# A change to a kernel

A Trainium2 kernel in raw Bass for eight cores. Each change is traced through the code before it is run; then its result is given, and at the end why.

## The inputs

From the reference program:

~~~python
kernel_name = 'mk_early_fusion_d2_tok_img768_r4_0912c6'
~~~

The reference program's inputs, by name, type and shape, before any split over the cores:

~~~text
x: float32 [32, 3, 64, 64]
txt: float32 [32, 77, 192]
L0_tok_W: float32 [192, 768]
L0_tok_b: float32 [192]
L0_attn_qkv_weight: float32 [576, 192]
L0_attn_qkv_bias: float32 [576]
L0_attn_proj_weight: float32 [192, 192]
L0_attn_proj_bias: float32 [192]
L0_ffn_gate_w: float32 [8, 192]
L0_ffn_shared_gate: float32 [2, 768, 192]
L0_ffn_shared_up: float32 [2, 768, 192]
L0_ffn_shared_down: float32 [2, 192, 768]
L0_ffn_routed_gate: float32 [8, 768, 192]
L0_ffn_routed_up: float32 [8, 768, 192]
L0_ffn_routed_down: float32 [8, 192, 768]
L1_attn_W_in: float32 [192, 1548]
L1_attn_conv_w: float32 [4, 1548]
L1_attn_theta_raw: float32 [1, 1, 12, 64, 1]
L1_attn_w_int_raw: float32 [1, 1, 6, 2, 64, 1]
L1_attn_decay_slopes: float32 [12]
L1_attn_score_scale: float32 [12]
L1_attn_score_bias: float32 [12]
L1_attn_phase_scale: float32 [12]
L1_attn_gated_norm_weight: float32 [1536]
L1_attn_W_readout: float32 [12, 128, 384]
L1_attn_W_gate: float32 [192, 1536]
L1_attn_W_out: float32 [2304, 192]
L1_ffn_ln1_g: float32 [192]
L1_ffn_ln1_b: float32 [192]
L1_ffn_qkv_w: float32 [576, 192]
L1_ffn_proj_w: float32 [192, 192]
L1_ffn_proj_b: float32 [192]
L1_ffn_ln2_g: float32 [192]
L1_ffn_ln2_b: float32 [192]
L1_ffn_gate_w: float32 [8, 192]
L1_ffn_gate_b: float32 [8]
L1_ffn_w1: float32 [8, 768, 192]
L1_ffn_b1: float32 [8, 768]
L1_ffn_w2: float32 [8, 192, 768]
L1_ffn_b2: float32 [8, 192]
~~~

## The kernel

This version passes the check below. Parts that the changes do not touch are left out, as marked.

~~~python
from contextlib import ExitStack, contextmanager
import numpy as np
import concourse.bass as bass
from concourse import mybir
F32 = mybir.dt.float32
BF16 = mybir.dt.bfloat16
I32 = mybir.dt.int32
ALU = mybir.AluOpType
ACT = mybir.ActivationFunctionType
X = mybir.AxisListType.X
NCORES = 8
BALL, NP_, NTXT, D = 32, 16, 77, 192
B = BALL // NCORES
L = NP_ + NTXT
T = B * L
TP = 124
TPG = 3
SPG = 4
GT = TP * TPG
G = T // GT
NTILE = T // TP
# ... lines 22 to 24 left out
HID, NE = 768, 8
IC = HID // 128
assert GT == SPG * L and G * GT == T and G == 1
class Core:
    def __init__(self, nc, ctx):
# ... lines 30 to 33 left out
        self.x0 = self.sb(ctx, "x0", [128, T])
        self.x1 = self.sb(ctx, "x1", [128, T])
# ... lines 36 to 39 left out
        self.eps6 = self.sb(ctx, "eps6", [128, 1])
        self.kbd = self.sb(ctx, "kbd", [128, HEADS // 4, SPG, 4, L])
        self.vo = self.sb(ctx, "vo", [L, SPG, HEADS, HD + 1])
        self.PS = ctx.enter_context(nc.psum_tensor("PS", [128, 8, 512], F32))
    def sb(self, ctx, name, shape, dt=F32):
        return ctx.enter_context(self.nc.sbuf_tensor(name, shape, dt))
# ... lines 46 to 58 left out
TTP = BALL * NTXT // NTT
# ... lines 60 to 62 left out
    at = first
# ... lines 64 to 89 left out
        rs_ready = k.sem(ctx, "em_rs_ready")
# ... lines 91 to 94 left out
        cut = NTT // 2
# ... lines 96 to 187 left out
def layernorm(k, tag, src, keep=None, gain=None, loads=None, add=None):
# ... lines 189 to 199 left out
        rs_ready = k.sem(ctx, tag + "rs_ready")
# ... lines 201 to 268 left out
        for dst, src in self.loads:
            sp.dma_start(dst, src).then_inc(self.w_in, 16)
def attention(k, tag, resid, aw, smooth=False, sync_work=None, pool_work=None):
    nc = k.nc
    NC = HEADS // 4
# ... lines 274 to 276 left out
    VA = HD + 1
    RING = 4
    with k.phase() as ctx:
        w0, w1, p0, p1 = aw.w0, aw.w1, aw.p0, aw.p1
        kbd, vo = k.kbd, k.vo
        qT = k.sb(ctx, tag + "qT", [128, NC, GT])
        P = k.sb(ctx, tag + "P", [L, RING, 4, L])
        PT = k.sb(ctx, tag + "PT", [L, RING, 4, L])
# ... lines 285 to 295 left out
        SB, KB, TB, TO, OB = (0, 1, 2), (3, 4, 5), (4, 5), 3, (6, 7)
        def after(e, sem, count):
            if count > 0:
                e.wait_ge(s[sem], count)
# ... lines 300 to 309 left out
        with nc.Block() as block:
# ... lines 311 to 440 left out
            def _(pe):
                ready(pe)
                def q_or_k(half, c):
                    wc = slice((half * NC + c) * 128, (half * NC + c + 1) * 128)
# ... lines 445 to 460 left out
                def turn(n):
# ... lines 462 to 466 left out
                    for j in range(4):
                        ins = pe.transpose(k.PS[0:L, TB[n % 2], j * L:(j + 1) * L], P[:, n % RING, j, :], k.ident[0:L, 0:L])
                    ins.then_inc(s["p_turned"], 1)
                def weigh(n):
# ... lines 471 to 474 left out
                    for j in range(4):
                        hd = 4 * c + j
                        ins = pe.matmul(result_of(u)[:, hd * VA:(hd + 1) * VA], PT[:, n % RING, j, :], vo[:, u, hd, :],
# ... lines 478 to 515 left out
class ExpertBuffers:
    def __init__(self, k, ctx, tag, up, down, n_up, gate, gate_b=None):
# ... lines 518 to 529 left out
        self.gate, self.gate_b = gate, gate_b
# ... lines 531 to 543 left out
        for dst, src in ((self.f0[:, h, :], self.up[e, 0:128, :]),
                         (self.f1[0:D1, h, :], self.up[e, 128:D, :]),
                         (self.f1[D1:2 * D1, h, :], self.up[e, 128:D, :]),
                         (self.fd[:, h, :].rearrange("p (c n) -> p c n", n=D),
                          self.down[e].rearrange("(c p) n -> p c n", p=128))):
            sp.dma_start(dst, src).then_inc(self.w_in[h], 16)
    def high(self, full, h, cols):
        return full[:, h, cols].bitcast(BF16)[:, 1::2]
    def low(self, po, e):
# ... lines 553 to 560 left out
class Router:
# ... lines 562 to 591 left out
    def logits(self, pe):
        k, eb = self.k, self.eb
        pe.wait_ge(eb.gate_in, 16 * eb.n_gate)
        for t in range(NTILE):
# ... lines 596 to 598 left out
            ins = pe.matmul(y, k.x1[0:D1, c], eb.g1[:, :], start=False, stop=True)
# ... lines 600 to 624 left out
    def after(self, v, ins):
        self.done += 1
        ins.then_inc(self.step, 1)
        v.wait_ge(self.step, self.done)
    def shift(self, v):
        k, eb, lg = self.k, self.eb, self.lg
        for e in range(NE):
            ins = v.memset(self.rank[:, :, e], float(NE - e))
# ... lines 633 to 676 left out
def experts(k, tag, cw, n_exp, eb, gated, on_softmax, b1=None, b2=None, sync_more=None, pool_more=None):
# ... lines 678 to 680 left out
    NB = 3
# ... lines 682 to 690 left out
    with k.phase() as ctx:
# ... lines 692 to 705 left out
        def after(e, sem, count):
            if count > 0:
                e.wait_ge(sem, count)
        with nc.Block() as block:
# ... lines 710 to 726 left out
            def _(pe):
                def first(e, c):
# ... lines 729 to 739 left out
                    for q in range(NQ):
# ... lines 741 to 747 left out
                        ins = pe.matmul(y, rl[:, h, w], xr[:, :], start=False, stop=True)
                    ins.then_inc(up_mm, 1)
                def second(e, c):
# ... lines 751 to 757 left out
                    for j in range(TPG):
# ... lines 759 to 764 left out
                        ins = pe.matmul(y, lo[:, c % NB, t], dh, start=False, stop=(c == IC - 1 and j != 0))
# ... lines 766 to 780 left out
            def _(act):
# ... lines 782 to 785 left out
                for e in range(n_exp):
                    for c in range(IC):
# ... lines 788 to 792 left out
                        else:
                            act.activation(up_bank(n), up_bank(n), ACT.Gelu,
                                           bias=b1s[:, e * IC + c:e * IC + c + 1]).then_inc(hf_ready, 1)
# ... lines 796 to 801 left out
            def _(v):
                def add(e, j):
# ... lines 804 to 833 left out
KH, KQ, HH = 12, 6, 64
NKC = KH // 2
NQC = KQ // 2
NZ = 1 + NKC + 2 * NQC
KS = 4
EX = 3 * HH
# ... lines 840 to 843 left out
assert len(KV_AT) == NKC == 6 and len(Q_AT) == NQC and NZ == 13
def heads_of(c):
    return 4 * (c // 2) + c % 2, 4 * (c // 2) + 2 + c % 2
class MixerWeights:
    def __init__(self, k, ctx, tag, a):
        sb = lambda n, shape: k.sb(ctx, tag + n, shape)
        self.wi0 = sb("wi0", [128, NWI * 128])
# ... lines 851 to 857 stand in the diff
        self.nw = sb("nw", [128, KH])
        self.hp = sb("hp", [128, 8])
        self.tw = sb("tw", [128, L])
        self.ones = sb("ones", [128, L])
# ... lines 862 to 868 stand in the diff
                           (self.wg0[:, :], a["mm_wg"][0:128, :]), (self.wg1[:, :], a["mm_wg"][128:256, :])]
        self.loads = self.out_loads + self.in_loads + self.gate_loads
        self.w_in = nc_sem(k, tag + "w_in")
        self.small_in = nc_sem(k, tag + "small_in")
        self.readout_in = nc_sem(k, tag + "readout_in")
    def load_small(self, sp):
        for dst, src in self.small_loads:
            sp.dma_start(dst, src).then_inc(self.small_in, 16)
    def load_part(self, sp, part):
        for dst, src in (self.readout_loads, self.out_loads, self.in_loads, self.gate_loads)[part]:
# ... lines 879 to 892 stand in the diff
    s = {n: k.sem(ctx, "mm_" + n) for n in ("par_a", "par_v", "tw_a", "par_ready", "tw_ready")}
    def scalar(act):
        act.wait_ge(mw.small_in, 16 * len(mw.small_loads))
        act.activation(par[:, TH, :], par[:, TH, :], ACT.Sigmoid).then_inc(s["par_a"], 1)
        act.activation(par[:, PSA, :], par[:, PSC, :], ACT.Abs).then_inc(s["par_a"], 1)
        act.activation(par[:, STH, :], par[:, PSC, :], ACT.Sign).then_inc(s["par_a"], 1)
        act.activation(par[:, WINT, :], par[:, WINT, :], ACT.Exp).then_inc(s["par_a"], 1)
        act.activation(hp[:, 3:4], hp[:, 2:3], ACT.Abs).then_inc(s["tw_a"], 1)
        act.wait_ge(s["tw_a"], 1)
        act.activation(hp[:, 4:5], hp[:, 3:4], ACT.Exp, scale=-1.0).then_inc(s["tw_a"], 1)
        act.wait_ge(s["tw_a"], 2)
        act.activation(hp[:, 5:6], hp[:, 4:5], ACT.Ln, bias=1.0).then_inc(s["par_a"], 1)
        act.wait_ge(s["tw_ready"], 1)
        act.activation(tw[:, :], tw[:, :], ACT.Exp, scale=hp[:, 7:8]).then_inc(s["tw_a"], 1)
        act.wait_ge(s["par_ready"], 2)
# ... lines 908 to 913 stand in the diff
        v.scalar_tensor_tensor(hp[:, 6:7], hp[:, 2:3], 0.0, hp[:, 5:6], ALU.max, ALU.add).then_inc(s["par_v"], 1)
        v.wait_ge(s["par_v"], 3)
        v.reciprocal(par[:, TMP, :], par[:, TMP, :]).then_inc(s["par_v"], 1)
        v.tensor_scalar(hp[:, 7:8], hp[:, 6:7], -1.0, None, ALU.mult).then_inc(s["tw_ready"], 1)
        v.wait_ge(s["par_v"], 4)
        v.scalar_tensor_tensor(par[:, WINT, :], par[:, WINT, :], float(HH) ** -0.5, par[:, TMP, :], ALU.mult, ALU.mult).then_inc(s["par_v"], 1)
        v.scalar_tensor_tensor(par[:, NSTH, :], par[:, TH, :], -1.0, par[:, STH, :], ALU.mult, ALU.mult).then_inc(s["par_v"], 1)
        v.tensor_scalar(par[:, CBIAS, :], par[:, TH, :], -1.0, float(np.pi / 2), ALU.mult, ALU.add).then_inc(s["par_ready"], 1)
# ... lines 922 to 924 left out
def memory_mixer(k, tag, mw):
    nc = k.nc
    NWO = 3 * NKC
    LAST = NKC - 1
    with k.phase() as ctx:
        wi0, wi1, wg0, wg1, wr, wo, cwt = mw.wi0, mw.wi1, mw.wg0, mw.wg1, mw.wr, mw.wo, mw.cwt
        par, hp, tw, ones, mean = mw.par, mw.hp, mw.tw, mw.ones, mw.mean
# ... lines 932 to 965 stand in the diff
        def loaded(e):
            e.wait_ge(mw.w_in, 16 * len(mw.loads))
        with nc.Block() as block:
            @block.sync
            def _(sp):
                sp.dma_start(sel[:, :, :, :], mw.sel_dram).then_inc(s["sel_in"], 16)
            @block.tensor
# ... lines 973 to 979 stand in the diff
                            pe.matmul(conv_out(0), wi0[:, wc], k.x0[:, t], start=(q == 0), stop=False)
                            ins = pe.matmul(conv_out(0), wi1[:, wc], k.x1[:, t], start=False, stop=(q == SPG - 1))
                        ins.then_inc(s["z_mm"], 1)
                        return
# ... lines 984 to 1030 stand in the diff
                        ins = pe.matmul(k.PS[:, RB, j * TP:(j + 1) * TP], rs[0:TP, j:j + 1].to_broadcast([TP, 128]),
# ... lines 1032 to 1037 stand in the diff
                        t = slice(j * TP, (j + 1) * TP)
# ... lines 1039 to 1059 stand in the diff
            @block.scalar
            def _(act):
# ... lines 1062 to 1077 stand in the diff
                def softplus_end():
                    act.wait_ge(s["sp_a"], 2)
# ... lines 1080 to 1169 stand in the diff
            def _(v):
                loaded(v)
# ... lines 1172 to 1178 stand in the diff
                        ins = v.scalar_tensor_tensor(zs[:, :, q:L], ps[:, :, 0:L - q], cwt[:, m, KS - 1 - q:KS - q], zs[:, :, q:L],
# ... lines 1180 to 1186 stand in the diff
                    v.scalar_tensor_tensor(st[:, :], st[:, :], 0.0, sa[:, :], ALU.max, ALU.add).then_inc(s["sp_v"], 1)
                    v.wait_ge(s["sp_v"], 1)
                    v.tensor_tensor(st[:, :], st[:, :], tw[:, :], ALU.mult).then_inc(s["sp_v"], 1)
                    v.wait_ge(s["sp_v"], 2)
                    v.tensor_scalar(pw[:, :], st[:, :], 1e-4, 5000.0, ALU.max, ALU.min).then_inc(s["sp_v"], 1)
                    v.wait_ge(s["sp_v"], 3)
                    v.tensor_tensor_scan(pd[:, :], ones[:, :], pw[:, :], 0.0, ALU.mult, ALU.add).then_inc(s["den_v"], 1)
                    v.wait_ge(s["den_v"], 1)
                    v.tensor_scalar(pd[:, :], pd[:, :], 1e-4, None, ALU.max).then_inc(s["den_v"], 1)
                    v.wait_ge(s["den_v"], 2)
                    v.reciprocal(iv[:, :], pd[:, :]).then_inc(s["den_v"], 1)
                    v.wait_ge(s["den_v"], 3)
                    v.wait_ge(s["wk_set"], 1)
# ... lines 1200 to 1245 stand in the diff
                def values(c):
                    v.wait_ge(s["th_ready"], 2 * c + 1)
# ... lines 1248 to 1271 stand in the diff
                v.wait_ge(s["rt_ready"], 1)
                v.reciprocal(rs[0:TP, :], rt[0:TP, :]).then_inc(s["rs_ready"], 1)
                scaled(0)
                for c in range(NKC):
                    if c + 1 < NKC:
                        scaled(c + 1)
                    values(c)
                v.wait_ge(s["wo_mm"], NWO)
                for j in range(TPG):
                    h = k.H[:, j * D:(j + 1) * D]
# ... lines 1282 to 1304 stand in the diff
        mw = MixerWeights(k, ctx, "mm_", a)
        with ExitStack() as part:
            eb = ExpertBuffers(k, part, "ex1_", a["ex1_up"], a["ex1_down"], 2 * HID, a["rt1_gate"])
            cw = k.sb(part, "cw1", [TP, NTILE * (NE + 2)])
            aw = AttentionWeights(k, part, "at1_", a["at1_w"], a["at1_proj"])
# ... lines 1310 to 1351 left out
def layout(x):
# ... lines 1353 to 1360 left out
    def full(w, last=None):
        rows = np.zeros((256,) + w.shape[1:], w.dtype)
        rows[0:D] = w
        if last is not None:
            rows[D] = last
        return rows
# ... lines 1367 to 1376 left out
    gate = np.concatenate([x["L0_ffn_routed_gate"], x["L0_ffn_shared_gate"]])
# ... lines 1378 to 1393 left out
    for q in range(SPG):
        each[:, q, q, 0:KH] = w[:, 0, 0:KH]
    a["mm_wi"] = full(np.concatenate([each.reshape(D, SPG * 128), w[:, 1:].reshape(D, (NZ - 1) * 128)], axis=1))
    w = chunks(x["L1_attn_conv_w"])
    w[:, 0] = np.tile(w[:, 0, 0:32], (1, SPG))
    a["mm_cw"] = w.transpose(2, 1, 0)
    ph = np.repeat(x["L1_attn_phase_scale"], HH)
    a["mm_par"] = np.stack([x["L1_attn_theta_raw"].reshape(-1)[pair], x["L1_attn_w_int_raw"].reshape(-1)[pair],
                            ph[pair]]).transpose(2, 0, 1)
# ... lines 1403 to 1415 stand in the diff
    a["mm_wo"] = np.concatenate([by_chunk[:, :, :128], rest], axis=1).reshape(3 * NKC, 128, D).transpose(1, 0, 2)
    a["c_sel"] = np.zeros((128, NKC, SPG, 128), np.float32)
    for c in range(NKC):
        for i, h in enumerate(heads_of(c)):
            for q in range(SPG):
                a["c_sel"][32 * q + h, c, q, HH * i:HH * i + HH] = 1
    a["c_dist"] = np.tile((MAXLEN - 1 - np.arange(L)).astype(np.float32), (128, 1))
# ... lines 1423 to 1430 left out
    half = NTILE
# ... lines 1432 to 1440 left out
def kernel(**inputs):
# ... lines 1442 to 1445 left out
    for core in range(NCORES):
        order = np.roll(np.arange(BALL), -core * B)
# ... lines 1448 to 1455 left out
~~~

## The check

Each version is built for the chip and then run in the instruction-level simulator with its race detector on. The run must end, and the outputs must be finite and agree with the reference within bounds. A version can fail by a data race, a semaphore race, a deadlock, NaN or inf, wrong values, a read of memory that it has not written, or a refusal by the build. The simulator fills memory that was never written with NaN and refuses most reads of bytes that still belong to an earlier tile. The race detector takes semaphore waits and drains, with what follows from them, as order. Queue order serves between TensorE's matmuls and transposes, except in the row-tile case below; on another engine it does not order a compute instruction's write after an earlier compute instruction's read, whatever the distance. It also counts as data races, when nothing orders them, two engines on one PSUM bank and 32-partition quadrant, reads included; two matmuls from different row tiles of one tiling mode into one bank and quadrant; and two Pool instructions in which different Q7 cores both read or both write the same 16 partitions, the cores being counted from each operand's start partition. A wait on an engine's compute instruction covers its earlier compute instructions. Most reads of SBUF or PSUM bytes last written under another tensor's name are refused, padding included.

## Change 1, to the kernel above

~~~diff
--- before.py
+++ after.py
@@ -851,7 +851,8 @@
         self.wi1 = sb("wi1", [128, NWI * 128])
         self.wg0 = sb("wg0", [128, KH * 128])
         self.wg1 = sb("wg1", [128, KH * 128])
-        self.wr = sb("wr", [128, KH, 2 * EX])
+        self.wr = sb("wr", [128, NKC, 2, 2 * EX])
+        self.half = sb("half", [128, 2])
         self.wo = sb("wo", [128, 3 * NKC, D])
         self.cwt = sb("cwt", [128, NZ, KS])
         self.par = sb("par", [128, 8, NKC])
@@ -862,7 +863,7 @@
         self.mean = sb("mean", [128, 1])
         self.sel_dram = a["c_sel"]
         self.small_loads = [(self.par[:, 0:3, :], a["mm_par"]), (self.hp[:, 0:3], a["mm_hp"]), (self.tw[:, :], a["c_dist"])]
-        self.readout_loads = [(self.nw[:, :], a["mm_nw"]), (self.wr[:, :, :], a["mm_wr"])]
+        self.readout_loads = [(self.nw[:, :], a["mm_nw"]), (self.wr[:, :, :, :], a["mm_wr"])]
         self.out_loads = [(self.wo[:, :, :], a["mm_wo"])]
         self.in_loads = [(self.wi0[:, :], a["mm_wi"][0:128, :]), (self.wi1[:, :], a["mm_wi"][128:256, :])]
         self.gate_loads = [(self.cwt[:, :, :], a["mm_cw"]),
@@ -879,14 +880,15 @@
             sp.dma_start(dst, src).then_inc(self.readout_in if part == 0 else self.w_in, 16)
     def scale(self, po):
         po.wait_ge(self.readout_in, 16 * len(self.readout_loads))
-        for hd in range(KH):
-            val, gate = ((0, 128), (320, 384)), ((128, 320),)
-            if hd % 4 < 2:
-                val, gate = ((0, 128), (256, 320)), ((128, 256), (320, 384))
-            for a, b in val:
-                po.tensor_scalar(self.wr[:, hd, a:b], self.wr[:, hd, a:b], self.nw[:, hd:hd + 1], 0.5, ALU.mult, ALU.mult)
-            for a, b in gate:
-                po.tensor_scalar(self.wr[:, hd, a:b], self.wr[:, hd, a:b], self.nw[:, hd:hd + 1], None, ALU.mult)
+        for c in range(NKC):
+            for part in range(2):
+                w = self.wr[:, c, part, :]
+                weight = self.nw[:, 2 * c + part:2 * c + part + 1]
+                po.tensor_scalar(w[:, 0:128], w[:, 0:128], weight, 0.5, ALU.mult, ALU.mult)
+                po.tensor_scalar(w[:, 128:256], w[:, 128:256], weight, None, ALU.mult)
+                for i in range(2):
+                    at = slice(256 + 64 * i, 320 + 64 * i)
+                    po.tensor_scalar(w[:, at], w[:, at], weight, self.half[:, i:i + 1], ALU.mult, ALU.mult)
 TH, WINT, PSC, TMP, PSA, STH, CBIAS, NSTH = range(8)
 def mixer_setup(k, ctx, mw):
     par, hp, tw = mw.par, mw.hp, mw.tw
@@ -908,6 +910,9 @@
     def vector(v):
         v.memset(mw.ones[:, :], 1.0)
         v.memset(mw.mean[:, :], 1.0 / (KH * 2 * HH))
+        for i in range(2):
+            v.memset(mw.half[64 * i:64 * i + 64, i:i + 1], 0.5)
+            v.memset(mw.half[64 * i:64 * i + 64, 1 - i:2 - i], 1.0)
         v.wait_ge(s["par_a"], 5)
         v.tensor_scalar(par[:, TH, :], par[:, TH, :], 2.999, 0.001, ALU.mult, ALU.add).then_inc(s["par_v"], 1)
         v.tensor_scalar(par[:, TMP, :], par[:, WINT, :], 1e-6, None, ALU.add).then_inc(s["par_v"], 1)
@@ -932,34 +937,46 @@
         sb = lambda n, *shape: k.sb(ctx, tag + n, [128, *shape])
         sel = sb("sel", NKC, SPG, 128)
         zz = sb("zz", NKC, 2, GT)
-        zq = sb("zq", NKC, GT)
+        zq = sb("zq", NQC, 2, GT)
         r = sb("r", NKC, GT)
         dd = sb("dd", NKC, GT)
         f = sb("f", 3, 2, GT)
         yg = sb("yg", NKC, 2, GT)
-        cs, ri = sb("cs", 2, 2, GT), sb("ri", 2, 2, GT)
+        cs = sb("cs", 2, 2, GT)
+        zw = sb("zw", 2, GT)
         ma, mb = sb("ma", 2, GT), sb("mb", 2, GT)
         sq = sb("sq", 2, 2, GT)
         z0, st, sa, pw, pd, iv = (sb(n, L) for n in ("z0", "st", "sa", "pw", "pd", "iv"))
         wk = sb("wk", 2, L)
         ms, rt, rs = (sb(n, NTILE) for n in ("ms", "rt", "rs"))
         yr, gr = dd, r
-        names = ("sel_in", "z_mm", "tap_a", "tap_v", "z_taken", "z_ready", "q_ready", "az_ready", "d_ready", "sp_a", "sp_ready",
-                 "sp_v", "den_v", "wk_set", "wk_ready", "r_a", "r_ready", "e_ready", "inv_ready", "bc_mm", "trig_ready",
-                 "csw_ready", "rot_ready", "run_v", "prod_ready", "f_ready", "g_mm", "g_ready", "h_ready", "sq_ready",
-                 "ssq_mm", "ms_ready", "rt_ready", "rs_ready", "rsb_mm", "ro_mm", "kept", "gs_ready", "th_ready", "y_ready", "wo_mm")
+        gt = k.kbd[:, :, :, :, :].rearrange("p c s j l -> p (c s j l)").rearrange("p (c i n) -> p c i n", c=NKC, i=2)
+        names = ("sel_in", "z_mm", "tap_a", "tap_v", "z_taken", "z0_ready", "z_ready", "q_ready", "n_ready", "az_ready", "d_ready",
+                 "sp_a", "sp_ready", "sp_v", "den_v", "wk_set", "wk_ready", "r_a", "r_ready", "e_ready", "inv_ready", "late_v",
+                 "late_ready", "w_mm", "rt_mm", "trig_ready", "zw_ready", "aw_ready", "rot_ready", "run_v", "prod_ready", "f_ready",
+                 "g_mm", "g_ready", "h_ready", "sq_ready", "ssq_mm", "ms_ready", "rt_ready", "rs_ready", "rsb_mm", "ro_mm", "kept",
+                 "gs_ready", "th_ready", "y_ready", "wo_mm")
         s = {n: k.sem(ctx, tag + n) for n in names}
-        CB = (0, 1, 6, 7, 0, 1, 6, 7, 0, 1, 0, 1, 0)
-        CBPREV = tuple(max((j for j in range(m) if CB[j] == CB[m]), default=-1) for m in range(NZ))
-        BC, GB, RO, SS, RB, OB = (2, 6), (4, 5), (0, 1), 4, 2, (4, 5)
+        ORDER = (1, 2, 3, 4, 5, 0, 6, 7, 8, 9, 10, 11, 12)
+        PLACE = {m: i for i, m in enumerate(ORDER)}
+        CB = (0, 1, 6, 7, 0, 1, 6, 7, 0, 1, 6, 7, 6)
+        CBPREV = tuple(max((j for j in range(i) if CB[j] == CB[i]), default=-1) for i in range(NZ))
+        GB = (4, 5, 4, 5, 4, 0, 1, 5, 4, 0, 1, 5)
+        GBPREV = tuple(max((j for j in range(g) if GB[j] == GB[g]), default=-1) for g in range(2 * NKC))
+        EARLY = 4
+        WB, RT, RO, SS, RB, OB = 2, 3, (0, 4), 7, 2, (4, 5)
         out_tile = lambda j: k.PS[0:TP, OB[j // 2], (j % 2) * D:(j % 2 + 1) * D]
-        conv_out = lambda m: k.PS[:, CB[m], 0:(L if m == 0 else GT)]
+        conv_out = lambda m: k.PS[:, CB[PLACE[m]], 0:(L if m == 0 else GT)]
         def zdst(m):
-            return z0[:, :] if m == 0 else zz[:, m - 1, 0, :] if m <= NKC else zq[:, m - 1 - NKC, :]
-        def spread(c, what):
-            return k.PS[:, BC[c % 2] + what, 0:GT]
+            if m == 0:
+                return z0[:, :]
+            if m <= NKC:
+                return zz[:, m - 1, 0, :]
+            return zq[:, (m - 1 - NKC) // 2, 1 - (m - 1 - NKC) % 2, :]
         def squares_out(c, j):
             return k.PS[0:TP, SS, 400 + c * NTILE + j:401 + c * NTILE + j]
+        def read_out(n):
+            return k.PS[:, RO[n % 2]:RO[n % 2] + 2, 0:GT]
         def after(e, sem, count):
             if count > 0:
                 e.wait_ge(s[sem], count)
@@ -973,7 +990,7 @@
             def _(pe):
                 loaded(pe)
                 def conv(m):
-                    after(pe, "z_taken", CBPREV[m] + 1)
+                    after(pe, "z_taken", CBPREV[PLACE[m]] + 1)
                     if m == 0:
                         for q in range(SPG):
                             wc, t = slice(q * 128, (q + 1) * 128), slice(q * L, (q + 1) * L)
@@ -984,47 +1001,49 @@
                     wc = slice((m + SPG - 1) * 128, (m + SPG) * 128)
                     pe.matmul(conv_out(m), wi0[:, wc], k.x0[:, :], start=True, stop=False)
                     pe.matmul(conv_out(m), wi1[:, wc], k.x1[:, :], start=False, stop=True).then_inc(s["z_mm"], 1)
-                def spread_weights(c):
+                def gate(g):
+                    after(pe, "g_ready", GBPREV[g] + 1)
+                    if GB[g] in CB:
+                        pe.wait_ge(s["z_taken"], max(i for i in range(NZ) if CB[i] == GB[g]) + 1)
+                    wc = slice(g * 128, (g + 1) * 128)
+                    y = k.PS[:, GB[g], 0:GT]
+                    pe.matmul(y, wg0[:, wc], k.x0[:, :], start=True, stop=False)
+                    pe.matmul(y, wg1[:, wc], k.x1[:, :], start=False, stop=True).then_inc(s["g_mm"], 1)
+                def spread(c, what):
+                    if what == 0:
+                        if c == 0:
+                            pe.wait_ge(s["sel_in"], 16)
+                            pe.wait_ge(s["wk_ready"], 2)
+                        after(pe, "zw_ready", c)
+                    else:
+                        after(pe, "run_v", 2 * c)
+                    for q in range(SPG):
+                        ins = pe.matmul(k.PS[:, (WB, RT)[what], q * L:(q + 1) * L], sel[:, c, q, :], wk[:, what, :], start=True, stop=True)
+                    ins.then_inc(s[("w_mm", "rt_mm")[what]], 1)
+                def squares(c):
                     if c == 0:
-                        pe.wait_ge(s["sel_in"], 16)
-                        pe.wait_ge(s["wk_ready"], 2)
-                    else:
-                        after(pe, "run_v", 2 * (c - 1))
-                        after(pe, "z_taken", 9)
-                    for q in range(SPG):
-                        for what in range(2):
-                            ins = pe.matmul(spread(c, what)[:, q * L:(q + 1) * L], sel[:, c, q, :], wk[:, what, :], start=True, stop=True)
-                    ins.then_inc(s["bc_mm"], 1)
-                def gates(c):
-                    after(pe, "h_ready", c)
-                    for i, hd in enumerate(heads_of(c)):
-                        wc = slice(hd * 128, (hd + 1) * 128)
-                        y = k.PS[:, GB[i], 0:GT]
-                        pe.matmul(y, wg0[:, wc], k.x0[:, :], start=True, stop=False)
-                        pe.matmul(y, wg1[:, wc], k.x1[:, :], start=False, stop=True).then_inc(s["g_mm"], 1)
-                def squares(c):
+                        pe.wait_ge(s["z_taken"], NZ)
                     pe.wait_ge(s["sq_ready"], 2 * c + 2)
                     for j in range(NTILE):
                         for i in range(2):
                             ins = pe.matmul(squares_out(c, j), sq[:, c % 2, i, j * TP:(j + 1) * TP], mean[:, :],
                                             start=(i == 0), stop=(i == 1))
                     ins.then_inc(s["ssq_mm"], 1)
-                def readout(c, i, q):
-                    n = 6 * c + 3 * i + q
+                def readout(c, q):
+                    n = 3 * c + q
                     if n == 0:
                         pe.wait_ge(s["z_taken"], NZ)
-                    if n >= 2:
-                        pe.wait_ge(s["kept"], kept_by(n - 2))
-                    pe.matmul(k.PS[:, RO[n % 2], 0:GT], wr[:, heads_of(c)[i], q * 128:(q + 1) * 128], f[:, c % 3, i, :],
-                              start=True, stop=True).then_inc(s["ro_mm"], 1)
-                def readouts(c):
-                    pe.wait_ge(s["h_ready"], c + 1)
-                    for i in range(2):
-                        for q in range(3):
-                            readout(c, i, q)
-                        if c == LAST and i == 0:
-                            squares(LAST - 1)
-                            squares(LAST)
+                        pe.wait_ge(s["g_ready"], 2 * NKC)
+                    if q == 0:
+                        pe.wait_ge(s["h_ready"], c + 1)
+                    after(pe, "kept", n - 1)
+                    for part in range(2):
+                        for i in range(2):
+                            rows = slice(64 * i, 64 * i + 64)
+                            ins = pe.matmul(k.PS[:, RO[n % 2] + i, 0:GT], wr[rows, c, part, q * 128:(q + 1) * 128],
+                                            f[rows, c % 3, part, :], start=(part == 0), stop=(part == 1))
+                            if part == 1:
+                                ins.then_inc(s["ro_mm"], 1)
                 def spread_scale():
                     pe.wait_ge(s["rs_ready"], 1)
                     for j in range(NTILE):
@@ -1032,6 +1051,8 @@
                                         k.ident[0:TP, 0:TP], start=True, stop=True)
                     ins.then_inc(s["rsb_mm"], 1)
                 def out_product(c, q):
+                    if c == 0 and q == 0:
+                        pe.wait_ge(s["kept"], 3 * NKC)
                     pe.wait_ge(s["y_ready"], 2 * c + (1, 1, 2)[q])
                     n = 3 * c + q
                     for j in range(TPG):
@@ -1039,21 +1060,42 @@
                         y = yg[:, c, q, t] if q < 2 else gr[:, c, t]
                         ins = pe.matmul(out_tile(j), y, wo[:, n, :], start=(n == 0 and j != 1), stop=(n == NWO - 1 and j != 0))
                     ins.then_inc(s["wo_mm"], 1)
-                for m in range(1 + NKC + 2):
+                conv(1)
+                conv(2)
+                conv(3)
+                gate(0)
+                conv(4)
+                conv(5)
+                gate(1)
+                conv(0)
+                conv(6)
+                gate(2)
+                conv(7)
+                conv(8)
+                gate(3)
+                gate(4)
+                conv(9)
+                spread(0, 0)
+                spread(0, 1)
+                for m in (10, 11, 12):
                     conv(m)
-                gates(0)
-                spread_weights(0)
-                for m in range(9, NZ):
-                    conv(m)
+                for g in range(5, 2 * NKC):
+                    gate(g)
+                spread(1, 0)
+                spread(1, 1)
                 for c in range(NKC):
-                    if c + 1 < NKC:
-                        spread_weights(c + 1)
-                        pe.wait_ge(s["h_ready"], c + 1)
-                        if c >= 1:
-                            squares(c - 1)
-                        gates(c + 1)
-                    readouts(c)
-                spread_scale()
+                    readout(c, 0)
+                    if c == LAST:
+                        squares(c)
+                    readout(c, 1)
+                    if c == LAST:
+                        spread_scale()
+                    readout(c, 2)
+                    if c + 2 < NKC:
+                        spread(c + 2, 0)
+                        spread(c + 2, 1)
+                    if c < LAST:
+                        squares(c)
                 for c in range(NKC):
                     for q in range(3):
                         out_product(c, q)
@@ -1062,16 +1104,16 @@
                 act.preload_act_table(ACT.Silu)
                 loaded(act)
                 def tap(m):
-                    act.wait_ge(s["z_mm"], m + 1)
+                    act.wait_ge(s["z_mm"], PLACE[m] + 1)
                     act.activation(zdst(m), conv_out(m), ACT.Copy, scale=cwt[:, m, KS - 1:KS]).then_inc(s["tap_a"], 1)
                 def silu(m):
-                    act.wait_ge(s["z_taken"], m + 1)
-                    act.activation(zdst(m), zdst(m), ACT.Silu).then_inc(s["z_ready" if m <= NKC else "q_ready"], 1)
-                def magnitude(c):
-                    act.wait_ge(s["z_ready"], c + 2)
-                    act.activation(zz[:, c, 1, :], zz[:, c, 0, :], ACT.Abs).then_inc(s["az_ready"], 1)
+                    act.wait_ge(s["z_taken"], PLACE[m] + 1)
+                    act.activation(zdst(m), zdst(m), ACT.Silu).then_inc(s["z0_ready" if m == 0 else "z_ready" if m <= NKC else "q_ready"], 1)
+                def gate(g):
+                    act.wait_ge(s["g_mm"], g + 1)
+                    act.activation(gt[:, g // 2, g % 2, :], k.PS[:, GB[g], 0:GT], ACT.Silu).then_inc(s["g_ready"], 1)
                 def softplus_start():
-                    act.wait_ge(s["z_ready"], 1)
+                    act.wait_ge(s["z0_ready"], 1)
                     act.activation(st[:, :], z0[:, :], ACT.Identity, scale=hp[:, 0:1], bias=hp[:, 1:2]).then_inc(s["sp_a"], 1)
                     act.wait_ge(s["sp_a"], 1)
                     act.activation(sa[:, :], st[:, :], ACT.Abs).then_inc(s["sp_a"], 1)
@@ -1080,90 +1122,101 @@
                     act.activation(sa[:, :], sa[:, :], ACT.Exp, scale=-1.0).then_inc(s["sp_a"], 1)
                     act.wait_ge(s["sp_a"], 3)
                     act.activation(sa[:, :], sa[:, :], ACT.Ln, bias=1.0).then_inc(s["sp_ready"], 1)
-                def divisor(c):
-                    act.wait_ge(s["az_ready"], c + 1)
-                    act.activation(r[:, c, :], zz[:, c, 1, :], ACT.Ln, scale=par[:, PSA, c:c + 1], bias=1.0).then_inc(s["r_a"], 1)
-                def inverse(c):
+                def divide(c):
+                    act.wait_ge(s["d_ready"], c + 1)
+                    act.activation(r[:, c, :], dd[:, c, :], ACT.Ln, scale=-1.0).then_inc(s["r_a"], 1)
                     act.wait_ge(s["r_a"], c + 1)
                     act.activation(r[:, c, :], r[:, c, :], ACT.Exp, scale=-1.0).then_inc(s["r_ready"], 1)
                 def trig(c):
-                    act.wait_ge(s["inv_ready"], c + 1)
-                    after(act, "rot_ready", c - 1)
+                    if c < EARLY:
+                        act.wait_ge(s["inv_ready"], c + 1)
+                    else:
+                        act.wait_ge(s["late_ready"], c - EARLY + 1)
+                    after(act, "prod_ready", c - 1)
                     act.activation(cs[:, c % 2, 0, :], r[:, c, :], ACT.Sin, scale=par[:, TH, c:c + 1], bias=par[:, CBIAS, c:c + 1])
                     act.activation(cs[:, c % 2, 1, :], r[:, c, :], ACT.Sin, scale=par[:, NSTH, c:c + 1],
                                    bias=par[:, STH, c:c + 1]).then_inc(s["trig_ready"], 1)
-                def gate(c):
-                    for i in range(2):
-                        y = k.PS[:, GB[i], 0:GT]
-                        act.wait_ge(s["g_mm"], 2 * c + i + 1)
-                        act.activation(y, y, ACT.Silu).then_inc(s["g_ready"], 1)
+                def magnitude(c):
+                    act.wait_ge(s["zw_ready"], c + 1)
+                    act.activation(zw[:, 1, :], zw[:, 0, :], ACT.Abs).then_inc(s["aw_ready"], 1)
                 def square(c):
                     act.wait_ge(s["h_ready"], c + 1)
                     after(act, "ssq_mm", c - 1)
                     for i in range(2):
                         act.activation(sq[:, c % 2, i, :], f[:, c % 3, i, :], ACT.Square).then_inc(s["sq_ready"], 1)
-                def keep(c):
-                    for i in range(2):
-                        for q, dst in ((0, zz), (1, yg)):
-                            n = 6 * c + 3 * i + q
-                            act.wait_ge(s["ro_mm"], n + 1)
-                            act.activation(dst[:, c, i, :], k.PS[:, RO[n % 2], 0:GT], ACT.Copy).then_inc(s["kept"], 1)
-                        n = 6 * c + 3 * i + 2
-                        low, high = slice(0, 64), slice(64, 128)
-                        vals, gts, to = ((low, high, low), (high, low, high))[i]
-                        act.wait_ge(s["ro_mm"], n + 1)
-                        act.activation(yr[to, c, :], k.PS[vals, RO[n % 2], 0:GT], ACT.Copy).then_inc(s["kept"], 1)
-                        act.activation(gr[to, c, :], k.PS[gts, RO[n % 2], 0:GT], ACT.Copy).then_inc(s["kept"], 1)
+                def keep(c, q):
+                    n = 3 * c + q
+                    act.wait_ge(s["ro_mm"], 2 * n + 2)
+                    if q < 2:
+                        act.activation((zz, yg)[q][:, c, :, :], read_out(n), ACT.Copy).then_inc(s["kept"], 1)
+                        return
+                    for i, (vals, gates) in enumerate(((slice(0, 64), slice(64, 128)), (slice(64, 128), slice(0, 64)))):
+                        to = slice(64 * i, 64 * i + 64)
+                        act.activation(yr[to, c, :], k.PS[vals, RO[n % 2] + i, 0:GT], ACT.Copy)
+                        ins = act.activation(gr[to, c, :], k.PS[gates, RO[n % 2] + i, 0:GT], ACT.Copy)
+                    ins.then_inc(s["kept"], 1)
                 def tanh(c):
                     act.wait_ge(s["gs_ready"], 2 * c + 1)
                     act.activation(yg[:, c, :, :], yg[:, c, :, :], ACT.Tanh, scale=0.5).then_inc(s["th_ready"], 1)
                     act.wait_ge(s["gs_ready"], 2 * c + 2)
                     act.activation(gr[:, c, :], gr[:, c, :], ACT.Tanh, scale=0.5).then_inc(s["th_ready"], 1)
-                for m in range(1 + NKC):
-                    tap(m)
-                    if m >= 1:
-                        silu(m - 1)
-                    if m == 2:
-                        softplus_start()
-                    if m >= 3:
-                        magnitude(m - 3)
-                silu(NKC)
-                magnitude(NKC - 2)
-                magnitude(NKC - 1)
+                tap(1)
+                tap(2)
+                silu(1)
+                tap(3)
+                silu(2)
+                gate(0)
+                tap(4)
+                silu(3)
+                tap(5)
+                silu(4)
+                gate(1)
+                tap(0)
+                silu(5)
+                tap(6)
+                silu(0)
+                softplus_start()
+                gate(2)
+                silu(6)
+                tap(7)
                 act.preload_act_table_set("natural_log_exp_and_others")
                 softplus_end()
-                tap(7)
                 for c in range(NKC):
-                    divisor(c)
-                    inverse(c)
-                    if c == 1:
-                        tap(8)
+                    if 8 + c < NZ:
+                        tap(8 + c)
+                    divide(c)
                 act.preload_act_table(ACT.Silu)
+                trig(0)
+                magnitude(0)
                 silu(7)
-                trig(0)
                 silu(8)
                 trig(1)
-                gate(0)
-                tap(9)
-                tap(10)
+                for g in (3, 4, 5, 6):
+                    gate(g)
                 silu(9)
-                tap(11)
                 silu(10)
-                tap(12)
+                magnitude(1)
+                gate(7)
+                gate(8)
                 silu(11)
                 silu(12)
+                for g in (9, 10, 11):
+                    gate(g)
                 for c in range(NKC):
-                    if 1 <= c < NKC - 1:
-                        trig(c + 1)
                     square(c)
-                    if c + 1 < NKC:
-                        gate(c + 1)
-                    else:
+                    if c == LAST:
                         act.preload_act_table(ACT.Sqrt)
-                    keep(c)
-                act.wait_ge(s["ms_ready"], 1)
-                act.activation(rt[0:TP, :], ms[0:TP, :], ACT.Sqrt, bias=k.eps6[0:TP, :]).then_inc(s["rt_ready"], 1)
-                act.preload_act_table(ACT.Tanh)
+                    keep(c, 0)
+                    if c == LAST:
+                        act.wait_ge(s["ms_ready"], 1)
+                        act.activation(rt[0:TP, :], ms[0:TP, :], ACT.Sqrt, bias=k.eps6[0:TP, :]).then_inc(s["rt_ready"], 1)
+                        act.preload_act_table(ACT.Tanh)
+                    if c + 2 < NKC:
+                        trig(c + 2)
+                    keep(c, 1)
+                    keep(c, 2)
+                    if c + 2 < NKC:
+                        magnitude(c + 2)
                 for c in range(NKC):
                     tanh(c)
             @block.vector
@@ -1172,7 +1225,8 @@
                 v.memset(wk[:, 1, 0:1], 0.0).then_inc(s["wk_set"], 1)
                 def taps(m):
                     n = 1 if m == 0 else SPG
-                    v.wait_ge(s["tap_a"], m + 1)
+                    at = PLACE[m]
+                    v.wait_ge(s["tap_a"], at + 1)
                     zs = zdst(m).rearrange("p (s l) -> p s l", s=n)
                     ps = conv_out(m).rearrange("p (s l) -> p s l", s=n)
                     for q in range(1, KS):
@@ -1180,7 +1234,7 @@
                                                      ALU.mult, ALU.add)
                         if q < KS - 1:
                             ins.then_inc(s["tap_v"], 1)
-                            v.wait_ge(s["tap_v"], 2 * m + q)
+                            v.wait_ge(s["tap_v"], 2 * at + q)
                     ins.then_inc(s["z_taken"], 1)
                 def weights():
                     v.wait_ge(s["sp_ready"], 1)
@@ -1200,46 +1254,50 @@
                     v.tensor_tensor(wk[:, 0, :], pw[:, :], iv[:, :], ALU.mult).then_inc(s["wk_ready"], 1)
                     v.tensor_tensor(wk[:, 1, 1:L], pd[:, 0:L - 1], iv[:, 1:L], ALU.mult).then_inc(s["wk_ready"], 1)
                 def weighted(c):
+                    v.wait_ge(s["w_mm"], c + 1)
+                    v.wait_ge(s["z_ready"], c + 1)
+                    after(v, "rot_ready", c)
+                    v.scalar_tensor_tensor(zw[:, 0, :], zz[:, c, 0, :], par[:, WINT, c:c + 1], k.PS[:, WB, 0:GT],
+                                           ALU.mult, ALU.mult).then_inc(s["zw_ready"], 1)
+                def refine(c):
+                    at = c - EARLY
+                    v.wait_ge(s["r_ready"], c + 1)
+                    v.wait_ge(s["d_ready"], c + 1)
+                    v.tensor_tensor(dd[:, c, :], dd[:, c, :], r[:, c, :], ALU.mult).then_inc(s["late_v"], 1)
+                    v.wait_ge(s["late_v"], at + 1)
+                    v.scalar_tensor_tensor(r[:, c, :], dd[:, c, :], 2.0, r[:, c, :], ALU.add, ALU.mult).then_inc(s["late_ready"], 1)
+                def rotate(c):
                     v.wait_ge(s["trig_ready"], c + 1)
-                    v.wait_ge(s["bc_mm"], c + 1)
-                    w = spread(c, 0).unsqueeze(1).to_broadcast([128, 2, GT])
-                    v.tensor_tensor(cs[:, c % 2, :, :], cs[:, c % 2, :, :], w, ALU.mult).then_inc(s["csw_ready"], 1)
-                def rotate(c):
-                    v.wait_ge(s["csw_ready"], c + 1)
-                    v.wait_ge(s["az_ready"], c + 1)
-                    after(v, "prod_ready", c - 1)
-                    v.scalar_tensor_tensor(ri[:, c % 2, :, :], cs[:, c % 2, :, :], par[:, WINT, c:c + 1], zz[:, c, :, :],
-                                           ALU.mult, ALU.mult).then_inc(s["rot_ready"], 1)
+                    v.wait_ge(s["aw_ready"], c + 1)
+                    v.tensor_tensor(cs[:, c % 2, :, :], cs[:, c % 2, :, :], zw[:, :, :], ALU.mult).then_inc(s["rot_ready"], 1)
                 def running(c):
                     v.wait_ge(s["rot_ready"], c + 1)
+                    v.wait_ge(s["rt_mm"], c + 1)
                     for h in range(2):
-                        x = ri[:, c % 2, h, :]
-                        v.tensor_tensor_scan(x, spread(c, 1), x, 0.0, ALU.mult, ALU.add).then_inc(s["run_v"], 1)
+                        x = cs[:, c % 2, h, :]
+                        v.tensor_tensor_scan(x, k.PS[:, RT, 0:GT], x, 0.0, ALU.mult, ALU.add).then_inc(s["run_v"], 1)
                 def products(c):
-                    v.wait_ge(s["run_v"], 2 * c + 2)
                     v.wait_ge(s["q_ready"], c - c % 2 + 2)
-                    for m, q in ((ma, 0), (mb, 1)):
-                        qq = zq[:, 2 * (c // 2) + q, :].unsqueeze(1).to_broadcast([128, 2, GT])
-                        ins = v.tensor_tensor(m[:, :, :], ri[:, c % 2, :, :], qq, ALU.mult)
+                    after(v, "f_ready", 2 * c)
+                    for h, m in enumerate((ma, mb)):
+                        v.wait_ge(s["run_v"], 2 * c + h + 1)
+                        x = cs[:, c % 2, h, :].unsqueeze(1).to_broadcast([128, 2, GT])
+                        ins = v.tensor_tensor(m[:, :, :], x, zq[:, c // 2, :, :], ALU.mult)
                     ins.then_inc(s["prod_ready"], 1)
                 def match(c):
                     v.wait_ge(s["prod_ready"], c + 1)
                     after(v, "ro_mm", 6 * (c - 2))
                     after(v, "sq_ready", 2 * (c - 2))
-                    for i in range(2):
-                        w = slice(64 * i, 64 * i + 64)
-                        v.tensor_tensor(f[0:64, c % 3, i, :], ma[w, 0, :], mb[w, 1, :], ALU.add).then_inc(s["f_ready"], 1)
-                        v.tensor_tensor(f[64:128, c % 3, i, :], ma[w, 1, :], mb[w, 0, :], ALU.subtract).then_inc(s["f_ready"], 1)
+                    v.tensor_tensor(f[:, c % 3, 0, :], ma[:, 1, :], mb[:, 0, :], ALU.add).then_inc(s["f_ready"], 1)
+                    v.tensor_tensor(f[:, c % 3, 1, :], mb[:, 1, :], ma[:, 0, :], ALU.subtract).then_inc(s["f_ready"], 1)
                 def gated(c):
                     v.wait_ge(s["g_ready"], 2 * c + 2)
-                    for i in range(2):
-                        v.wait_ge(s["f_ready"], 4 * c + 2 * i + 2)
-                        ins = v.tensor_tensor(f[:, c % 3, i, :], f[:, c % 3, i, :], k.PS[:, GB[i], 0:GT], ALU.mult)
-                    ins.then_inc(s["h_ready"], 1)
+                    v.wait_ge(s["f_ready"], 2 * c + 2)
+                    v.tensor_tensor(f[:, c % 3, :, :], f[:, c % 3, :, :], gt[:, c, :, :], ALU.mult).then_inc(s["h_ready"], 1)
                 def scaled(c):
                     if c == 0:
                         v.wait_ge(s["rsb_mm"], 1)
-                        v.wait_ge(s["kept"], 8 * NKC)
+                    v.wait_ge(s["kept"], 3 * c + 3)
                     rb = k.PS[:, RB, 0:GT]
                     v.tensor_tensor(yg[:, c, :, :], yg[:, c, :, :], rb.unsqueeze(1).to_broadcast([128, 2, GT]), ALU.mult).then_inc(s["gs_ready"], 1)
                     v.tensor_tensor(gr[:, c, :], gr[:, c, :], rb, ALU.mult).then_inc(s["gs_ready"], 1)
@@ -1248,24 +1306,22 @@
                     v.scalar_tensor_tensor(yg[:, c, :, :], yg[:, c, :, :], 1.0, zz[:, c, :, :], ALU.add, ALU.mult).then_inc(s["y_ready"], 1)
                     v.wait_ge(s["th_ready"], 2 * c + 2)
                     v.scalar_tensor_tensor(gr[:, c, :], gr[:, c, :], 1.0, yr[:, c, :], ALU.add, ALU.mult).then_inc(s["y_ready"], 1)
-                for m in range(1 + NKC):
+                for m in ORDER[0:8]:
                     taps(m)
                 weights()
-                taps(7)
-                taps(8)
+                for m in ORDER[8:NZ]:
+                    taps(m)
                 weighted(0)
-                rotate(0)
-                running(0)
-                for m in range(9, NZ):
-                    taps(m)
+                refine(EARLY)
+                refine(EARLY + 1)
                 for c in range(NKC):
+                    rotate(c)
+                    running(c)
                     products(c)
+                    if c + 1 < NKC:
+                        weighted(c + 1)
                     match(c)
                     gated(c)
-                    if c + 1 < NKC:
-                        weighted(c + 1)
-                        rotate(c + 1)
-                        running(c + 1)
                 v.wait_ge(s["ssq_mm"], NKC)
                 v.tensor_reduce(ms[0:TP, :], k.PS[0:TP, SS, 400:400 + NKC * NTILE].rearrange("p (c j) -> p j c", j=NTILE),
                                 X, ALU.add).then_inc(s["ms_ready"], 1)
@@ -1282,23 +1338,27 @@
                     v.scalar_tensor_tensor(h, out_tile(j), rs[0:TP, j:j + 1], h, ALU.mult, ALU.add)
             @block.gpsimd
             def _(po):
-                def divide(c):
+                def divisor(c):
+                    d = dd[:, c, :]
+                    po.wait_ge(s["z_ready"], c + 1)
+                    po.tensor_scalar(d, zz[:, c, 0, :], 0.0, -2.0, ALU.max, ALU.mult).then_inc(s["n_ready"], 1)
+                    po.wait_ge(s["n_ready"], c + 1)
+                    po.tensor_tensor(d, zz[:, c, 0, :], d, ALU.add).then_inc(s["az_ready"], 1)
                     po.wait_ge(s["az_ready"], c + 1)
-                    po.tensor_scalar(dd[:, c, :], zz[:, c, 1, :], par[:, PSA, c:c + 1], 1.0, ALU.mult, ALU.add).then_inc(s["d_ready"], 1)
+                    po.tensor_scalar(d, d, par[:, PSA, c:c + 1], -1.0, ALU.mult, ALU.add).then_inc(s["d_ready"], 1)
                 def refine(c):
-                    po.wait_ge(s["d_ready"], c + 1)
                     po.wait_ge(s["r_ready"], c + 1)
                     po.tensor_tensor(dd[:, c, :], dd[:, c, :], r[:, c, :], ALU.mult).then_inc(s["e_ready"], 1)
                     po.wait_ge(s["e_ready"], 2 * c + 1)
-                    po.tensor_scalar(dd[:, c, :], dd[:, c, :], -1.0, 2.0, ALU.mult, ALU.add).then_inc(s["e_ready"], 1)
+                    po.tensor_scalar(dd[:, c, :], dd[:, c, :], 2.0, None, ALU.add).then_inc(s["e_ready"], 1)
                     po.wait_ge(s["e_ready"], 2 * c + 2)
                     po.tensor_tensor(r[:, c, :], dd[:, c, :], r[:, c, :], ALU.mult).then_inc(s["inv_ready"], 1)
                 for c in range(NKC):
-                    divide(c)
-                for c in range(NKC):
+                    divisor(c)
+                for c in range(EARLY):
                     refine(c)
-def kept_by(n):
-    return n // 3 * 4 + (1, 2, 4)[n % 3]
+                po.wait_ge(s["h_ready"], NKC)
+                po.memset(k.kbd[:, :, :, :, :], 0.0)
 def program(nc, a, out):
     with ExitStack() as ctx:
         k = Core(nc, ctx)
@@ -1403,13 +1463,16 @@
     each = np.zeros((32, 3), np.float32)
     each[0:KH] = np.stack([x["L1_attn_score_scale"], x["L1_attn_score_bias"], x["L1_attn_decay_slopes"]], axis=1)
     a["mm_hp"] = np.tile(each, (SPG, 1))
-    a["mm_nw"] = x["L1_attn_gated_norm_weight"].reshape(KH, 128).T
-    a["mm_wg"] = full(x["L1_attn_W_gate"])
+    by_part = np.array([[[h * 2 * HH + part * HH + f for h in heads_of(c) for f in range(HH)] for part in range(2)]
+                        for c in range(NKC)]).reshape(-1)
+    a["mm_nw"] = x["L1_attn_gated_norm_weight"].reshape(-1)[by_part].reshape(KH, 128).T
+    a["mm_wg"] = full(x["L1_attn_W_gate"][:, by_part])
     val, gt = np.arange(EX), EX + np.arange(EX)
     even = np.concatenate([val[:128], gt[:128], val[128:], gt[128:]])
     odd = np.concatenate([val[:128], gt[:128], gt[128:], val[128:]])
     order = np.stack([odd if h % 4 >= 2 else even for h in range(KH)])
-    a["mm_wr"] = np.take_along_axis(x["L1_attn_W_readout"], order[:, None, :], axis=2).transpose(1, 0, 2)
+    w = np.take_along_axis(x["L1_attn_W_readout"], order[:, None, :], axis=2).reshape(KH * 2 * HH, 2 * EX)
+    a["mm_wr"] = w[by_part].reshape(NKC, 2, 128, 2 * EX).transpose(2, 0, 1, 3)
     w = x["L1_attn_W_out"].reshape(KH, EX, D)
     by_chunk = w[[list(heads_of(c)) for c in range(NKC)]]
     rest = by_chunk[:, :, 128:].reshape(NKC, 1, 128, D)
~~~

### Trace

1. The hunks in order.
   - MixerWeights: `wr` becomes [128, NKC, 2, 2*EX]; `half` [128, 2] is new.
   - `scale`: loops over chunk and part, using `half` as a second pointer scalar.
   - Setup `vector`: four memsets of `half`.
   - Mixer buffers: `zq` reshaped, `ri` removed, `zw` added, `gt` is a view of `k.kbd`. Semaphores are renamed. New tables `ORDER`, `PLACE`, `CB`, `GB`, `GBPREV`; banks WB=2, RT=3, RO=(0,4), SS=7, RB=2, OB=(4,5).
   - PE: `conv`, a new `gate(g)`, `spread(c, what)`, `readout(c, q)` with 64-row operands, and a new order.
   - ACT: `gate` into `gt`, `divide`, `magnitude` on `zw`, `keep(c, q)`, and a new order.
   - DVE: `weighted`, `refine`, `rotate`, `products`, `match`, `gated`, and a new order.
   - Pool: `divisor`, a shorter `refine`, and a closing memset of `kbd`.
   - Host: `by_part` reorders `mm_nw`, `mm_wg` and `mm_wr`.

2. `scale`. Rows 0-63 hold the first head of `heads_of(c)` (h%4 < 2, order `even`), rows 64-127 the second (`odd`). Columns 256:320 are values for `even` and gates for `odd`. `half[0:64, 0]` is 0.5 and `half[64:128, 0]` is 1.0, which fits; column 1 mirrors it. Are the memsets ordered before Pool's reads? `scale` waits only on `readout_in`. The call sites of `scale` and `mixer_setup` are left out, so this stays undecided.

3. Sizes. `gt` needs 6*2*372 = 4464 elements. `kbd` has HEADS//4 * 4*4*93 = 1488 * HEADS//4, which matches with 12 heads. That count is on a left-out line, but the `q`/`k` chunking agrees with it. `zq` keeps its size; `ri` (5952 bytes) gives way to `zw` (2976).

4. Arithmetic of match. `zdst` puts the first q chunk at index 1 and the second at index 0. So `ma` = cos times (q1, q0) and `mb` = sin times (q1, q0). `ma[1] + mb[0]` = cos·q0 + sin·q1, and `mb[1] - ma[0]` = sin·q0 − cos·q1. Both equal the old forms.
   The divisor gives d = −(1 + PSA·|z|), Ln uses `scale=-1.0`, and refine gives (2 + d·r)·r. These agree with the old values.

5. Row tiles in readout. i=0 uses rows 0-63 and bank RO[n%2]; i=1 uses rows 64-127 and the next bank. Do two row tiles share a bank? For n even, banks 0 and 1; for n odd, 4 and 5; each bank always sees the same row tile. Reuse waits `after(pe, "kept", n - 1)`, which counts tile n−2. Closed.

6. The conv ring. Positions 0..12 have banks 0,1,6,7,0,1,6,7,0,1,6,7,6. Position 12 has predecessor 10, so `conv(12)` waits z_taken >= 11. PE issues 1,2,3,4,5,0,6,...,12, the same order as `ORDER`. ACT taps and DVE taps keep it too.

7. The first part across queues. PE `gate(0)` comes after conv(3), and ACT `gate(0)` comes after tap(3). PE gate(2) waits g_ready >= 1 (bank 4, predecessor 0). PE gate(3) waits >= 2 and gate(4) waits >= 3. ACT issues gates 0, 1 and 2 before `softplus_end`, so g_ready reaches 3. DVE `weights()` then supplies wk_ready, spread(0,0) and spread(0,1) run, and w_mm and rt_mm are 1. Convs 10-12 follow. This stretch moves.

8. The ACT divide loop. tap(8)..tap(12) interleave with divide; d_ready comes from Pool, which waits on z_ready only. DVE finishes its taps, then `weighted(0)` with w_mm >= 1, giving zw_ready = 1. ACT trig(0), magnitude(0) (zw_ready >= 1), silu(7), silu(8) and trig(1) all have what they wait for.

9. The gates from 5 on. GB by index: 0:4, 1:5, 2:4, 3:5, 4:4, 5:0, 6:1, 7:5, 8:4, 9:0, 10:1, 11:5. PE after conv(12) runs `for g in range(5, 2 * NKC): gate(g)` and only then `spread(1, 0)`.
   - g=5: z_taken >= 9. g=6: z_taken >= 10. Met.
   - g=7: predecessor 3, g_ready >= 4. g=8: predecessor 4, >= 5.
   - g=9: predecessor 5, >= 6. g=10: predecessor 6, >= 7.
   - g=11: predecessor 7, g_ready >= 8.

   ACT after trig(1) runs `for g in (3, 4, 5, 6): gate(g)`, which brings g_ready to 7. Then come silu(9), silu(10), and `magnitude(1)`, with `gate(7)` after it.

10. Can magnitude(1) run before gate(7)? It waits `act.wait_ge(s["zw_ready"], c + 1)`, that is zw_ready >= 2. The second increment is on DVE `weighted(1)`, after products(0). `weighted(1)` waits `v.wait_ge(s["w_mm"], c + 1)`, that is w_mm >= 2. The first w_mm is from spread(0,0); the second is the last matmul of spread(1,0), behind PE gate(11). PE gate(11) waits g_ready >= 8, and the eighth increment is ACT gate(7), behind magnitude(1).
    The cycle is ACT magnitude(1) → DVE weighted(1) → PE spread(1,0) → PE gate(11) → ACT gate(7) → magnitude(1).

11. Is there another source for any of these counts? `g_ready` is incremented only in ACT `gate`, one per call: 0,1,2 and 3-6 make 7. `w_mm` is incremented only in `spread(c, 0)`. `zw_ready` is incremented only in `weighted`. Could PE pass the wait? A semaphore wait placed ahead of gate(11) on PE's stream blocks what comes after it, and the Trainium skill's TensorE page allows only LDWEIGHTS to be pulled ahead, with MATMULs in program order. So the cycle does not depend on timing.

12. The remaining places, briefly. RB=2 is written after rs_ready, which covers DVE's last `weighted`. `zw` reuse: weighted(c) waits rot_ready >= c, behind aw_ready. `cs` reuse: trig(c) waits prod_ready >= c−1. `f` reuse: ro_mm >= 6(c−2). At c = LAST, squares(5) follows readout(5,0), ACT square(5) precedes keep(5,0), and ms_ready follows ssq_mm = 6; no second cycle there. The `kbd` memset waits h_ready >= 6, after all reads of `gt`.

13. Weighing. The `half` ordering is undecided because its callers are not shown, and it is only a possibility. The cycle of step 10 is certain on every schedule and rests on printed lines: g_ready stands at 7 while gate(11) needs 8. The forecast is that the mixer stops, with PE at gate(11), ACT at magnitude(1), DVE at weighted(1).

Verdict before the run: it deadlocks (chance of passing: 3 in 100).

### Result

The version deadlocked.

~~~text
DeadlockException: Deadlock detected!
simulate(): machine quiescent with 52 timeline(s) still parked — deadlock:
  core 0 I-3488: parked on SemWait { wait: SyncWait { sync_type: semaphore, id: 230, ant_name: Some("mm_g_ready"), wait_mode: sem_ge_imm, wait_value: Some(8), wait_reg: None }, receive_overhead_ns: 29 }
  core 0 I-3865: parked on SemWait { wait: SyncWait { sync_type: semaphore, id: 223, ant_name: Some("mm_zw_ready"), wait_mode: sem_ge_imm, wait_value: Some(2), wait_reg: None }, receive_overhead_ns: 8 }
[cut]
~~~

## Trying a fix

Step 10 found this cycle. The printed line has I-3488 parked on `mm_g_ready` for 8, which is PE gate(11), and I-3865 parked on `mm_zw_ready` for 2, which is ACT magnitude(1). The repair lets `gate(7)` run ahead of `magnitude(1)`; moving one ACT call does that.

~~~diff
--- before.py
+++ after.py
@@ -1196,5 +1196,4 @@
                 silu(9)
                 silu(10)
-                magnitude(1)
                 gate(7)
                 gate(8)
@@ -1203,4 +1202,5 @@
                 for g in (9, 10, 11):
                     gate(g)
+                magnitude(1)
                 for c in range(NKC):
                     square(c)
~~~

ACT gates 7 to 11 now wait only for PE gates, and those wait for at most 8 counts of g_ready, so PE reaches `spread(1, 0)` and `weighted(1)` can feed the moved `magnitude(1)`. No count or buffer size changes, and the later loop shows no second cycle. The open risk is the order of the `half` memsets against `scale`, whose callers are left out, along with whatever the deadlock hid in values or races. Chance of passing: 77 in 100.

The patched version passed the check.

The run confirms that moving `magnitude(1)` behind ACT gates 7 to 11 cures the cycle; the patched version was not run on a chip. No wait is added or dropped. The patch gives up the early `magnitude(1)`: `rotate(1)` on DVE now comes behind those gates and behind silu 11 and 12. PE is another place to mend: `spread(1, 0)` could be issued ahead of `gate(11)`. The forecast says rightly that the callers of `scale` are left out.

## Why change 1 failed

The deciding rule is that each engine's stream stops at an unmet wait, as the parked waits in the message show. A count for which a stream waits, and which can come, directly or through other engines, only after a later instruction of that same stream, never arrives, whatever the schedule. The Trainium skill's page on debugging hangs lists an unsatisfiable set of semaphore waits as a usual cause of a hang, so a chip would hang as well (not run).

Before the change, ACT `magnitude` waited only for `z_ready`, and PE issued `spread_weights(c + 1)` ahead of `gates(c + 1)`, so no such circle could close.

The trace in hindsight. The forecast was right. Step 10 decided it, with the count of 7 from step 9 and the search for other incrementers in step 11; the two printed waits are the ones it named. The DVE wait of step 13 is not in the uncut part of the message.

One step has a false word. Step 8 says Pool's `divisor` "waits on z_ready only"; it also waits on `n_ready` and `az_ready`, which are Pool's own earlier increments, so nothing changes.

Step 2 left the order of the `half` memsets open because the callers are left out. The patched version keeps those lines, so the check had no complaint there. Step 3 took the 12 heads from a left-out line; the patched version also passed with the `gt` view.

To carry over. When a change interleaves two chains of work on in-order engines, write the issue order of each engine side by side and check that no wait, a ring-reuse wait included, needs an increment that can come, directly or through other engines, only after later work of the waiting engine, here `gate(11)` ahead of `spread(1, 0)` against `magnitude(1)` ahead of `gate(7)`.
